# Reordering of the per-step work in the layer-1 attention pipeline on the Tensor, Vector and Scalar engines

A Trainium2 kernel in raw Bass, reviewed for correctness before it was run.

## The reference

~~~python
import numpy as np
import jax
import jax.numpy as jnp
def _softmax(x, axis=-1):
    return jax.nn.softmax(x, axis=axis)
def _gelu(x):
    return jax.nn.gelu(x, approximate=True)
def _silu(x):
    return jax.nn.silu(x)
def _sigmoid(x):
    return jax.nn.sigmoid(x)
def _layernorm(x, axis=-1, eps=1e-05):
    m = jnp.mean(x, axis=axis, keepdims=True)
    v = jnp.var(x, axis=axis, keepdims=True)
    return (x - m) / jnp.sqrt(v + eps)
def _scatter_add(tgt, idx, src, axis=0):
    return tgt.at[idx].add(src)
def _segment_sum(src, seg, n):
    return jax.ops.segment_sum(src, seg, n)
kernel_name = 'mk_recurrent_d2_jaxref_r8_880052'
def setup_inputs(seed: int=0):
    np.random.seed(seed)
    _w = jnp.asarray
    def _L0_attn_setup():
        import math
        import jax, jax.numpy as jnp
        import numpy as np
        H = 32
        NOPE = 64
        ROPE = 64
        VD = 128
        QHD = NOPE + ROPE
        KVR = 32
        EPS = 1e-06
        def _yarn_cos_sin(seq_len, dim=ROPE, base=10000.0, factor=128.0, beta_fast=32.0, beta_slow=1.0, orig_max=1024, mscale=1.0, mscale_all_dim=1.0):
            def corr_dim(r):
                return dim * math.log(orig_max / (r * 2 * math.pi)) / (2 * math.log(base))
            low = max(math.floor(corr_dim(beta_fast)), 0)
            high = min(math.ceil(corr_dim(beta_slow)), dim - 1)
            hi = high + 0.001 if low == high else float(high)
            ramp = np.clip((np.arange(dim // 2, dtype=np.float32) - low) / (hi - low), 0.0, 1.0)
            inv_freq_mask = 1.0 - ramp
            freq_extra = 1.0 / base ** (np.arange(0, dim, 2, dtype=np.float32) / dim)
            freq_inter = freq_extra / factor
            inv_freq = freq_inter * (1.0 - inv_freq_mask) + freq_extra * inv_freq_mask
            t = np.arange(seq_len, dtype=np.float32)
            freqs = np.outer(t, inv_freq)
            emb = np.concatenate([freqs, freqs], axis=-1)
            def gm(s, m):
                return 1.0 if s <= 1 else 0.1 * m * math.log(s) + 1.0
            ms = gm(factor, mscale) / gm(factor, mscale_all_dim)
            return (jnp.asarray(np.cos(emb) * ms), jnp.asarray(np.sin(emb) * ms))
        def _rmsnorm(x, w, eps=EPS):
            var = jnp.mean(jnp.square(x), axis=-1, keepdims=True)
            return x * jax.lax.rsqrt(var + eps) * w
        def _deinterleave(x):
            d = x.shape[-1]
            x = x.reshape(*x.shape[:-1], d // 2, 2)
            return jnp.concatenate([x[..., 0], x[..., 1]], axis=-1)
        def _rotate_half(x):
            d = x.shape[-1] // 2
            return jnp.concatenate([-x[..., d:], x[..., :d]], axis=-1)
        def _apply_rope(x, cos, sin):
            return x * cos + _rotate_half(x) * sin
        key = jax.random.key(seed)
        ks = jax.random.split(key, 6)
        B, S, D = (1, 256, 512)
        std = 0.02
        return {'x': jax.random.normal(ks[0], (B, S, D), dtype=jnp.float32), 'wq_a': jax.random.normal(ks[1], (128, D), dtype=jnp.float32) * std, 'q_a_ln_w': jnp.ones((128,), dtype=jnp.float32), 'wq_b': jax.random.normal(ks[2], (H * QHD, 128), dtype=jnp.float32) * std, 'wkv_a': jax.random.normal(ks[3], (KVR + ROPE, D), dtype=jnp.float32) * std, 'kv_a_ln_w': jnp.ones((KVR,), dtype=jnp.float32), 'wkv_b': jax.random.normal(ks[4], (H * (NOPE + VD), KVR), dtype=jnp.float32) * std, 'wo': jax.random.normal(ks[5], (D, H * VD), dtype=jnp.float32) * std}
    _L0_attn_in = _L0_attn_setup()
    def _L0_ffn_setup():
        import jax, jax.numpy as jnp
        import numpy as np
        IMAGE_START_POS = 34
        Q_START = IMAGE_START_POS + 72 + 1
        Q_END = -1
        LORA_ALPHA = 32
        LORA_RANK = 16
        SCALING = LORA_ALPHA / LORA_RANK
        key = jax.random.key(seed)
        ks = jax.random.split(key, 7)
        B_, S, D, O, E, R = (4, 256, 512, 512, 8, LORA_RANK)
        s = 0.02
        return {'x': jax.random.normal(ks[0], (B_, S, D), jnp.float32), 'W': jax.random.normal(ks[1], (O, D), jnp.float32) * s, 'b': jax.random.normal(ks[2], (O,), jnp.float32) * s, 'A': jax.random.normal(ks[3], (E, R, D), jnp.float32) * s, 'B': jax.random.normal(ks[4], (E, O, R), jnp.float32) * s, 'router_W': jax.random.normal(ks[5], (E, D), jnp.float32) * s, 'router_b': jax.random.normal(ks[6], (E,), jnp.float32) * s}
    _L0_ffn_in = _L0_ffn_setup()
    def _L1_attn_setup():
        import jax, jax.numpy as jnp
        import numpy as np
        B, C, L = (64, 64, 512)
        key = jax.random.key(seed)
        x = jax.random.normal(key, (B, C, L), dtype=jnp.float32)
        return {'x': x}
    _L1_attn_in = _L1_attn_setup()
    def _L1_ffn_setup():
        import jax, jax.numpy as jnp
        import numpy as np
        H, F, E, K = (512, 800, 8, 2)
        B, S = (1, 64)
        key = jax.random.key(seed)
        k0, k1, k2, k3, k4 = jax.random.split(key, 5)
        x = jax.random.normal(k0, (B, S, H), dtype=jnp.float32)
        gate_w = jax.random.normal(k1, (E, H), dtype=jnp.float32) * 0.02
        w1 = jax.random.normal(k2, (E, F, H), dtype=jnp.float32) * 0.02
        w3 = jax.random.normal(k3, (E, F, H), dtype=jnp.float32) * 0.02
        w2 = jax.random.normal(k4, (E, H, F), dtype=jnp.float32) * 0.02
        return {'x': x, 'gate_w': gate_w, 'w1': w1, 'w2': w2, 'w3': w3}
    _L1_ffn_in = _L1_ffn_setup()
    _d = {'L0_attn_x': _L0_attn_in['x'], 'L0_attn_wq_a': _L0_attn_in['wq_a'], 'L0_attn_q_a_ln_w': _L0_attn_in['q_a_ln_w'], 'L0_attn_wq_b': _L0_attn_in['wq_b'], 'L0_attn_wkv_a': _L0_attn_in['wkv_a'], 'L0_attn_kv_a_ln_w': _L0_attn_in['kv_a_ln_w'], 'L0_attn_wkv_b': _L0_attn_in['wkv_b'], 'L0_attn_wo': _L0_attn_in['wo'], 'L0_ffn_W': _L0_ffn_in['W'], 'L0_ffn_b': _L0_ffn_in['b'], 'L0_ffn_A': _L0_ffn_in['A'], 'L0_ffn_B': _L0_ffn_in['B'], 'L0_ffn_router_W': _L0_ffn_in['router_W'], 'L0_ffn_router_b': _L0_ffn_in['router_b'], 'L1_ffn_gate_w': _L1_ffn_in['gate_w'], 'L1_ffn_w1': _L1_ffn_in['w1'], 'L1_ffn_w2': _L1_ffn_in['w2'], 'L1_ffn_w3': _L1_ffn_in['w3']}
    _x0 = _d['L0_attn_x']
    _d['L0_attn_x'] = jax.random.normal(jax.random.fold_in(jax.random.key(seed), 1), (8, 256, 512), dtype=_x0.dtype)
    del _x0
    return _d
def reference(L0_attn_x, L0_attn_wq_a, L0_attn_q_a_ln_w, L0_attn_wq_b, L0_attn_wkv_a, L0_attn_kv_a_ln_w, L0_attn_wkv_b, L0_attn_wo, L0_ffn_W, L0_ffn_b, L0_ffn_A, L0_ffn_B, L0_ffn_router_W, L0_ffn_router_b, L1_ffn_gate_w, L1_ffn_w1, L1_ffn_w2, L1_ffn_w3):
    def _L0_attn_ref(x, wq_a, q_a_ln_w, wq_b, wkv_a, kv_a_ln_w, wkv_b, wo):
        import math
        import jax, jax.numpy as jnp
        import numpy as np
        H = 32
        NOPE = 64
        ROPE = 64
        VD = 128
        QHD = NOPE + ROPE
        KVR = 32
        EPS = 1e-06
        def _yarn_cos_sin(seq_len, dim=ROPE, base=10000.0, factor=128.0, beta_fast=32.0, beta_slow=1.0, orig_max=1024, mscale=1.0, mscale_all_dim=1.0):
            def corr_dim(r):
                return dim * math.log(orig_max / (r * 2 * math.pi)) / (2 * math.log(base))
            low = max(math.floor(corr_dim(beta_fast)), 0)
            high = min(math.ceil(corr_dim(beta_slow)), dim - 1)
            hi = high + 0.001 if low == high else float(high)
            ramp = np.clip((np.arange(dim // 2, dtype=np.float32) - low) / (hi - low), 0.0, 1.0)
            inv_freq_mask = 1.0 - ramp
            freq_extra = 1.0 / base ** (np.arange(0, dim, 2, dtype=np.float32) / dim)
            freq_inter = freq_extra / factor
            inv_freq = freq_inter * (1.0 - inv_freq_mask) + freq_extra * inv_freq_mask
            t = np.arange(seq_len, dtype=np.float32)
            freqs = np.outer(t, inv_freq)
            emb = np.concatenate([freqs, freqs], axis=-1)
            def gm(s, m):
                return 1.0 if s <= 1 else 0.1 * m * math.log(s) + 1.0
            ms = gm(factor, mscale) / gm(factor, mscale_all_dim)
            return (jnp.asarray(np.cos(emb) * ms), jnp.asarray(np.sin(emb) * ms))
        def _rmsnorm(x, w, eps=EPS):
            var = jnp.mean(jnp.square(x), axis=-1, keepdims=True)
            return x * jax.lax.rsqrt(var + eps) * w
        def _deinterleave(x):
            d = x.shape[-1]
            x = x.reshape(*x.shape[:-1], d // 2, 2)
            return jnp.concatenate([x[..., 0], x[..., 1]], axis=-1)
        def _rotate_half(x):
            d = x.shape[-1] // 2
            return jnp.concatenate([-x[..., d:], x[..., :d]], axis=-1)
        def _apply_rope(x, cos, sin):
            return x * cos + _rotate_half(x) * sin
        B, S, D = x.shape
        m = 0.1 * 1.0 * math.log(128.0) + 1.0
        softmax_scale = QHD ** (-0.5) * m * m
        q = _rmsnorm(x @ wq_a.T, q_a_ln_w) @ wq_b.T
        q = q.reshape(B, S, H, QHD)
        q_nope, q_pe = (q[..., :NOPE], q[..., NOPE:])
        ckv_kpe = x @ wkv_a.T
        ckv, k_pe = (ckv_kpe[..., :KVR], ckv_kpe[..., KVR:])
        kv = _rmsnorm(ckv, kv_a_ln_w) @ wkv_b.T
        kv = kv.reshape(B, S, H, NOPE + VD)
        k_nope, v = (kv[..., :NOPE], kv[..., NOPE:])
        cos, sin = _yarn_cos_sin(S)
        q_pe = _apply_rope(_deinterleave(q_pe), cos[None, :, None, :], sin[None, :, None, :])
        k_pe = _apply_rope(_deinterleave(k_pe), cos[None, :, :], sin[None, :, :])
        q_full = jnp.concatenate([q_nope, q_pe], axis=-1)
        k_full = jnp.concatenate([k_nope, jnp.broadcast_to(k_pe[:, :, None, :], (B, S, H, ROPE))], axis=-1)
        scores = jnp.einsum('bqhd,bkhd->bhqk', q_full, k_full) * softmax_scale
        causal = jnp.tril(jnp.ones((S, S), dtype=bool))
        scores = jnp.where(causal[None, None], scores, jnp.finfo(scores.dtype).min)
        attn = jax.nn.softmax(scores, axis=-1)
        out = jnp.einsum('bhqk,bkhd->bqhd', attn, v).reshape(B, S, H * VD)
        return out @ wo.T
    def _L0_ffn_ref(x, W, b, A, B, router_W, router_b):
        import jax, jax.numpy as jnp
        import numpy as np
        IMAGE_START_POS = 34
        Q_START = IMAGE_START_POS + 72 + 1
        Q_END = -1
        LORA_ALPHA = 32
        LORA_RANK = 16
        SCALING = LORA_ALPHA / LORA_RANK
        x_q = x[:, Q_START:Q_END, :]
        q = x_q.mean(axis=1)
        logits = q @ router_W.T + router_b
        routing = jax.nn.softmax(logits, axis=-1)
        base = x @ W.T + b
        t = jnp.einsum('bsd,erd->bser', x, A)
        lora = jnp.einsum('bser,eor,be->bso', t, B, routing) * SCALING
        return base + lora
    def _L1_attn_ref(x):
        import jax, jax.numpy as jnp
        import numpy as np
        B, C, L = (64, 64, 512)
        b, c, l = x.shape
        q = jnp.transpose(x, (2, 0, 1))
        scale = jnp.asarray(c, x.dtype) ** 0.5
        scores = jnp.einsum('lnc,lmc->lnm', q, q) / scale
        prob = jax.nn.softmax(scores, axis=-1)
        msg = jnp.einsum('lnm,lmc->lnc', prob, q)
        return x + jnp.transpose(msg, (1, 2, 0))
    def _L1_ffn_ref(x, gate_w, w1, w2, w3):
        import jax, jax.numpy as jnp
        import numpy as np
        H, F, E, K = (512, 800, 8, 2)
        B, S = (1, 64)
        b, s, h = x.shape
        xt = x.reshape(-1, h)
        T = xt.shape[0]
        logits = xt @ gate_w.T
        probs = jax.nn.softmax(logits, axis=-1)
        top_vals, top_idx = jax.lax.top_k(probs, K)
        top_vals = top_vals / jnp.sum(top_vals, axis=-1, keepdims=True)
        w_full = jnp.zeros((T, E), dtype=xt.dtype).at[jnp.arange(T)[:, None], top_idx].add(top_vals)
        h1 = jnp.einsum('th,efh->tef', xt, w1)
        h3 = jnp.einsum('th,efh->tef', xt, w3)
        act = jax.nn.silu(h1) * h3
        expert_out = jnp.einsum('tef,ehf->teh', act, w2)
        y = jnp.einsum('te,teh->th', w_full, expert_out)
        return y.reshape(b, s, h)
    x = L0_attn_x
    xn = _layernorm(x, axis=-1)
    s = _L0_attn_ref(xn, L0_attn_wq_a, L0_attn_q_a_ln_w, L0_attn_wq_b, L0_attn_wkv_a, L0_attn_kv_a_ln_w, L0_attn_wkv_b, L0_attn_wo)
    g = _silu(_L0_ffn_ref(xn, L0_ffn_W, L0_ffn_b, L0_ffn_A, L0_ffn_B, L0_ffn_router_W, L0_ffn_router_b))
    x = x + s * g
    xn = _layernorm(x, axis=-1)
    s = _L1_attn_ref(xn)
    g = _silu(_L1_ffn_ref(xn, L1_ffn_gate_w, L1_ffn_w1, L1_ffn_w2, L1_ffn_w3))
    x = x + s * g
    return x
_drawn_inputs = setup_inputs
def setup_inputs(seed=0):
    import zlib
    import numpy as np
    out = dict(_drawn_inputs(seed))
    spreads = {'L0_attn_q_a_ln_w': (1.0, 0.6), 'L0_attn_kv_a_ln_w': (1.0, 0.6)}
    factors = {'L0_attn_wq_a': 8.0,
     'L0_attn_wq_b': 8.0,
     'L0_attn_wkv_a': 6.703,
     'L0_attn_wkv_b': 6.364,
     'L0_attn_wo': 7.035,
     'L0_ffn_W': 7.728,
     'L0_ffn_b': 8.0,
     'L0_ffn_A': 8.0,
     'L0_ffn_B': 8.0,
     'L0_ffn_router_W': 8.0,
     'L0_ffn_router_b': 8.0,
     'L1_ffn_gate_w': 8.0,
     'L1_ffn_w1': 8.0,
     'L1_ffn_w2': 8.0,
     'L1_ffn_w3': 8.0}
    for name, (base, spread) in spreads.items():
        noise = np.random.default_rng([zlib.crc32(name.encode()), seed]).standard_normal(out[name].shape)
        drawn = base * np.exp(spread * noise) if base else spread * noise
        out[name] = jnp.asarray(drawn.astype(out[name].dtype))
    for name, factor in factors.items():
        out[name] = (out[name] * factor).astype(out[name].dtype)
    return out
~~~

## The kernel before

This version passed the check below.

Parts that the change does not touch are left out, as marked.

~~~python
import math
from contextlib import ExitStack
import numpy as np
import concourse.bass as bass
from concourse import mybir
F32 = mybir.dt.float32
F32R = mybir.dt.float32r
BF16 = mybir.dt.bfloat16
I32 = mybir.dt.int32
ALU = mybir.AluOpType
ACT = mybir.ActivationFunctionType
AX = mybir.AxisListType
ds = bass.ds
P = 128
NB, SEQ, D = 8, 256, 512
NT = NB * SEQ // P
KT_PER_D = D // P
H, NOPE, ROPE, VD, KVR, QR = 32, 64, 64, 128, 32, 128
KC = ROPE + KVR
QKW = QR + KC
NE, RANK = 8, 16
E, FF = 8, 800
FT = FF // P
FR = FF - FT * P
MSCALE = 0.1 * math.log(128.0) + 1.0
SCALE = (NOPE + ROPE) ** -0.5 * MSCALE * MSCALE
LORA_SCALE = 2.0
MEAN_FROM, MEAN_TO = 107, 255
LN_EPS, RMS_EPS = 1e-5, 1e-6
BIG = -1.0e30
HIGH, LOW = 0, 1
PASSES = ((HIGH, HIGH), (HIGH, LOW), (LOW, HIGH))
NBLK = 2 * NB * SEQ // P + E - 1
PT_RING = 8
CONSTS = {}
# ... lines 36 to 40 left out
NCONST = _at
LAYER1_AT, LAYER2_AT = CONSTS["causal"][0], CONSTS["same_l"][0]
W13 = KT_PER_D * 2 * FF
SLOT = W13 + (FT + 1) * D
CHUNK = 2 * FF
CHUNKS = ([(k * 2 * FF, P, 2 * FF) for k in range(KT_PER_D)] +
          [(W13 + t * D, P, FT // 2 * D) for t in (0, FT // 2)] + [(W13 + FT * D, 3 * FR, D)])
REST_LOW = slice(0, FR)
REST_ALOW = slice(2 * FR, 3 * FR)
def shape_constants():
# ... lines 51 to 75 left out
    put("earlier_e", np.tile((e[None, :] < e[:, None]).reshape(1, -1), (P, 1)))
    put("tile_starts", np.tile([-1] + [P * k for k in range(1, 16)], (P, 1)))
    put("block_ids", np.tile(np.arange(NBLK), (P, 1)))
# ... lines 79 to 90 left out
def build(nc, a, out):
    with ExitStack() as ctx:
        s = Stages(nc, ctx, a, out)
        def sb(scope, name, shape, dt=F32):
            return scope.enter_context(nc.sbuf_tensor(name, shape, dt))
# ... lines 96 to 107 left out
        s.bank = [ctx.enter_context(nc.psum_tensor(f"bank{i}", [P, 1024], F32)) for i in range(4)]
        s.x1 = nc.dram_tensor("x_after_layer1", [NB * SEQ, D], F32, kind="Internal").ap()
        s.gates = nc.dram_tensor("gates", [NB * SEQ, D], F32, kind="Internal").ap()
        s.gates_stored = s.sem("gates_stored")
        s.messages = nc.dram_tensor("layer2_attention", [NB * SEQ, D], F32, kind="Internal").ap()
        s.xs = nc.dram_tensor("rows_by_expert", [NBLK * P, D], F32, kind="Internal").ap()
        s.ys = nc.dram_tensor("results_by_row", [NBLK * P, D], F32, kind="Internal").ap()
# ... lines 115 to 148 left out
class Stages:
# ... lines 150 to 153 left out
    def psum(self, i):
        return self.bank[i // 2][:, 512 * (i % 2):512 * (i % 2) + 512]
    def const(self, name, pattern=None, **k):
        at, n = CONSTS[name]
        v = self.C[:, at - self.C_from:at - self.C_from + n]
        return v.rearrange(pattern, **k) if pattern else v
    def sem(self, name):
        return self.ctx.enter_context(self.nc.semaphore(name))
# ... lines 162 to 172 left out
def first_projections(s):
# ... lines 174 to 184 left out
    W = s.carve(KT_PER_D, D)
    A = s.carve(KT_PER_D, P)
    B = s.carve(D)
# ... lines 188 to 199 left out
    GROUPS = ((0, 1), (1, 3), (3, 6), (6, 11), (11, 16))
# ... lines 201 to 215 left out
    with nc.Block() as block:
# ... lines 217 to 249 left out
        def _(act):
# ... lines 251 to 266 left out
            def fold_leaves(i):
                act.wait_ge(foldo, i + 1)
                nc.scalar.activation(s.Wo[:, HIGH, i], psum(6 + i % 2), ACT.Copy).then_inc(foldo_out, 1)
            junks = Chain(act, junk_done)
            turn_out(0)
            for t in range(NT):
                if t + 1 < NT:
                    turn_out(t + 1)
                if t == 2:
                    act.wait_ge(rope_in, 16)
                    nc.scalar.activation(wq[:, HIGH, :, 0:ROPE], rope_raw, ACT.Copy).then_inc(rope_high, 1)
                act.wait_ge(qka_out, t + 1)
                if t:
# ... lines 280 to 292 left out
        def _(dve):
# ... lines 294 to 299 left out
            for g, (t0, t1) in enumerate(GROUPS):
# ... lines 301 to 306 left out
                step.wait()
                v.tensor_scalar(mv[:, q, 1], mv[:, q, 1], LN_EPS, None, ALU.add).then_inc(var_ready, 1)
                if g + 1 < len(GROUPS):
                    statistics(g + 1)
# ... lines 311 to 318 left out
            for g in range(2):
                dve.wait_ge(foldq_out, g + 1)
                v.tensor_tensor(wq[:, LOW, 16 * g:16 * g + 16, ROPE:KC], psum(4 + g).rearrange("p (h c) -> p h c", h=16),
                                wq[:, HIGH, 16 * g:16 * g + 16, ROPE:KC], ALU.subtract).then_inc(foldq_low, 1)
            def fold_rest(i):
                dve.wait_ge(foldo_out, i + 1)
                v.tensor_tensor(s.Wo[:, LOW, i], psum(6 + i % 2), s.Wo[:, HIGH, i], ALU.subtract).then_inc(foldo_low, 1)
            dve.wait_ge(means, 1)
            v.tensor_copy(qm[0:NB], psum(6)[0:NB]).then_inc(means_out, 1)
# ... lines 328 to 331 left out
            step.then(v.tensor_reduce(m8[0:NB], lg[0:NB], AX.X, ALU.max))
            v.tensor_scalar(m8[0:NB], m8[0:NB], -1.0, None, ALU.mult).then_inc(logits_out, 2)
            dve.wait_ge(exps, 1)
            step.then(v.reciprocal(sm8[0:NB], sm8[0:NB]))
# ... lines 336 to 340 left out
            for t in range(NT):
                ps = psum(2 + t % 2)
                dve.wait_ge(lo_done, t + 1)
                if t >= 2:
                    dve.wait_ge(gate_done, t - 1)
                v.tensor_scalar(tT[:, t % 2], ps[:, 256:256 + P], rt[:, t // 2:t // 2 + 1], None,
                                ALU.mult).then_inc(tT_ready, 1)
                v.tensor_copy(s.QKA[:, t], ps[:, 0:QKW]).then_inc(qka_out, 1)
                if t == 3:
                    dve.wait_ge(rope_high, 1)
                    v.tensor_tensor(wq[:, LOW, :, 0:ROPE], rope_raw, wq[:, HIGH, :, 0:ROPE],
                                    ALU.subtract).then_inc(foldq_low, 1)
                dve.wait_ge(gate_done, t + 1)
                v.tensor_tensor(XN[:, t], psum(4 + t % 2), bias, ALU.add).then_inc(gate_out, 1)
# ... lines 355 to 428 left out
def rsqrt_refined(v, step, r, root, x):
    step.then(v.reciprocal(r, root))
    step.then(v.tensor_tensor(root, r, r, ALU.mult))
    step.then(v.tensor_tensor(root, root, x, ALU.mult))
    step.then(v.tensor_scalar(root, root, -0.5, 1.5, ALU.mult, ALU.add))
    step.then(v.tensor_tensor(r, r, root, ALU.mult))
def normalise_latents(s):
    nc, sem, psum, const, ident = s.nc, s.sem, s.psum, s.const, s.ident
    QKA = s.QKA
# ... lines 438 to 449 left out
    with nc.Block() as block:
# ... lines 451 to 459 left out
        def _(dve):
# ... lines 461 to 471 left out
            for g in range(4):
                dve.wait_ge(tq, 4 + g + 1)
                v.tensor_scalar(s.KT[0:KC, 512 * g:512 * g + 512], psum(4 + g)[0:KC], SCALE, None, ALU.mult)
        @block.gpsimd
        def _(pool):
# ... lines 477 to 508 left out
def attention(s):
    nc, sem, psum, const, ident = s.nc, s.sem, s.psum, s.const, s.ident
    X = s.X
    s.at = s.keep
    QT = s.carve(2, H, P)
    Pr = s.carve(4, 4, SEQ)
    PT = s.PT
    OT = s.OT
# ... lines 517 to 521 left out
    qs, Wq = s.qs, s.Wq
    nb, sm, rs = s.carve(2, 4), s.carve(2, 4), s.carve(2, 4)
    st, mv = s.carve(6), s.carve(2)
    half = ROPE // 2
    cos = const("cos", "p (k c) -> p k c", k=2)
    sin = const("sin", "p (k c) -> p k c", k=2)
    (scored, bias_ready, expd, summed, normed, chunk_done, roped, q_added, q_turned, q_out, p_turned, p_out,
     k1_turned, k1_out, pv_done, o_out, proj_done, proj_used, x_done, q_staged, q_low, v_staged, x_summed,
     stats_done, o_low) = (sem(n) for n in (
         "scored", "bias_ready", "expd", "summed", "normed", "chunk_done", "roped", "q_added", "q_turned",
         "q_out", "p_turned", "p_out", "k1_turned", "k1_out", "pv_done", "o_out", "proj_done", "proj_used",
         "x_done", "q_staged", "q_low", "v_staged", "x_summed",
         "stats_done", "o_low"))
    gate_in = [sem(f"gate_in{i}") for i in range(2)]
    LAST = NB - 1
    PRO = 8
    def scores_bank(m):
        return s.bank[m % 2]
    def k1_before(m):
        return m - 1 if m < 2 else max(0, m - 9)
    def kw(m):
        return P if m % 16 < 8 else SEQ
    def pt_slot(m, kt):
        return m % 8 if m < 8 else (m % 4) * 2 + kt
    def heads(m):
        u = m % 8
        return [4 * (4 * (u // 4) + ii) + u % 4 for ii in range(4)]
    class PE:
        def __init__(self, pe):
            self.pe = pe
        def chunk(self, b, m, n):
            pe = self.pe
            qt = (m // 8 + 1) % 2
            pe.wait_ge(chunk_free := roped, n + PRO) if not (isinstance(n, int) and n + PRO <= 0) else None
            if m % 8 == 0:
                pe.wait_ge(q_low, 1 if m < 0 else b * 2 + (2 if m == 0 else 3))
            u = m % 8
            for i, (of_q, of_w) in enumerate(PASSES):
# ... lines 560 to 562 left out
        def turn_q(self, b, m, n):
            pe = self.pe
            pe.wait_ge(q_added, n + PRO)
            if not (isinstance(n, int) and n + PRO <= 1):
                pe.wait_ge(q_out, n + PRO - 1)
            if m >= 0 and not (isinstance(b, int) and b == 0 and k1_before(m) <= 0):
                pe.wait_ge(k1_out, b * 8 + k1_before(m))
            for hh in range(4):
                last = nc.tensor.transpose(psum(4)[0:KC, P * hh:P * hh + P], qtok[:, (m - 1) % 2, hh], ident)
            last.then_inc(q_turned, 1)
        def score(self, b, m, n):
            pe = self.pe
            qt, u = m // 8, m % 8
            pe.wait_ge(q_out, b * 16 + 8 * qt + 4 * (u // 4 + 1))
            if not (isinstance(n, int) and n < 2):
                pe.wait_ge(expd, n - 1)
            w = kw(m)
            ps = scores_bank(m)
            for hh, h in enumerate(heads(m)):
                nc.tensor.matmul(ps[:, w * hh:w * hh + w], QT[0:KC, qt, h], s.KT[0:KC, ds(b * SEQ, w)],
                                 start=True, stop=False, skip_group_check=True)
                last = nc.tensor.matmul(ps[:, w * (hh + 1) - P:w * (hh + 1)], s.identb[:, :], s.maskb[:, :],
                                        start=False, stop=True, skip_group_check=True)
            last.then_inc(scored, 1)
        def turn_p(self, m, n, kt):
            pe = self.pe
            pe.wait_ge(normed, n + 1)
            if kt == 0 and not (isinstance(n, int) and n < 1):
                pe.wait_ge(p_out, n)
            for hh in range(4):
                last = nc.tensor.transpose(psum(5 - kt)[:, P * hh:P * hh + P],
                                           Pr[:, m % 4, hh, P * kt:P * kt + P], ident)
            last.then_inc(k1_turned if kt else p_turned, 1)
        def values(self, b, g, n):
            pe = self.pe
            last_m = 4 * g + 3
            pe.wait_ge(p_out, n + 1)
            if kw(last_m) == SEQ:
                pe.wait_ge(k1_out, b * 8 + (last_m - 8) + 1)
            if not (isinstance(n, int) and n < 4):
                pe.wait_ge(o_low, b * 4 + g)
            if g == 0:
                pe.wait_ge(v_staged, b + 1)
            tiles = kw(last_m) // P
            for kt in range(tiles):
                for j in range(4):
                    last = nc.tensor.matmul(psum(7)[32 * j:32 * j + 32], cks[:, kt], PT[:, pt_slot(4 * g + j, kt)],
                                            start=(kt == 0), stop=(kt == tiles - 1))
            last.then_inc(pv_done, 1)
        def project(self, b, qt):
            pe = self.pe
            pe.wait_ge(o_low, b * 4 + 2 * qt + 2)
            for p, (of_o, of_w) in enumerate(PASSES):
                for i in range(8):
                    last = nc.tensor.matmul(psum(6), OT[:, of_o, P * i:P * i + P], s.Wo[:, of_w, i],
                                            start=(p == 0 and i == 0), stop=(p == 2 and i == 7))
            last.then_inc(proj_done, 1)
    def last_entry(b):
        return isinstance(b, int) and b >= LAST
    def chunk_here(b, m, live):
        return live and not (last_entry(b) and m >= 8)
    def chunk_turned(b, m, live):
        return live and not (last_entry(b) and m >= 9)
    def chunks_before(b, m, n, live):
        return n + PRO if not last_entry(b) or (b == LAST and m <= 8) else 16 * NB
    def parts(b, m, first):
        def behind(lag):
            if m - lag >= 0:
                return b, m - lag
            return None if first else (b - 1, m - lag + 16)
        return behind
    def pe_step(pe, b, m, first=False, live=True):
        n = b * 16 + m
        w = PE(pe)
        behind = parts(b, m, first)
        if m in (5, 13) and not (first and m == 5) or (not live and m == 3):
            bb, qt = (b - 1, 1) if m in (5, 3) else (b, 0)
            pe.wait_ge(roped, chunks_before(b, m, n, live))
            w.project(bb, qt)
        if live:
            w.score(b, m, n)
            if chunk_here(b, m, live):
                if m in (5, 13) and not (first and m == 5):
                    pe.wait_ge(proj_used, b * 2 if m == 5 else b * 2 + 1)
                w.chunk(b, m, n)
        three = behind(3)
        if three and (live or m < 3) and three[1] % 4 == 3:
            w.values(three[0], three[1] // 4, n - 3)
        two = behind(2)
        if two and (live or m < 2):
            if kw(two[1]) == SEQ:
                if last_entry(b) and (b > LAST or m > 10):
                    pe.wait_ge(k1_out, two[0] * 8 + two[1] - 8)
                else:
                    pe.wait_ge(q_out, min(n + PRO - 1, 16 * NB) if last_entry(b) else n + PRO - 1)
                w.turn_p(two[1], n - 2, 1)
            w.turn_p(two[1], n - 2, 0)
        if chunk_turned(b, m, live):
            w.turn_q(b, m, n)
    def dve_step(dve, b, m, first=False, live=True):
        v = nc.vector
        n = b * 16 + m
        behind = parts(b, m, first)
        if m == 3 and live:
            if not first:
                dve.wait_ge(pv_done, b * 4)
            v.tensor_copy(cks, s.KR[:, ds(b * 2, 2), ROPE:KC]).then_inc(v_staged, 1)
        tile = None
        if m in (5, 13) and not (first and m == 5) or (not live and m == 3):
            tile = b * 2 - 1 if m in (5, 3) else b * 2
            dve.wait_ge(proj_done, tile + 1)
            if not (isinstance(tile, int) and tile == 0):
                dve.wait_ge(x_done, tile)
                dve.wait_ge(stats_done, tile * 3)
            dve.wait_ge(gate_in[0 if m == 13 else 1], b * 16 + 16 if m == 13 else b * 16)
            v.tensor_tensor(x_new, psum(6), gate[:, 0 if m == 13 else 1], ALU.mult).then_inc(proj_used, 1)
            dve.wait_ge(proj_used, tile + 1)
            v.tensor_tensor(x_new, X[:, ds(tile, 1)].rearrange("p t n -> p (t n)"), x_new, ALU.add).then_inc(x_summed, 1)
        if live:
            par, w = m % 2, kw(m)
            dve.wait_ge(scored, n + 1)
            v.tensor_reduce(nb[:, par], scores_bank(m)[:, 0:4 * w].rearrange("p (h k) -> p h k", h=4), AX.X,
                            ALU.max, negate=True).then_inc(bias_ready, 1)
            if chunk_here(b, m, live):
                rope(dve, b, m, n)
            if m in (1, 9) and not last_entry(b):
                tile = b * 2 + (2 if m == 1 else 3)
                dve.wait_ge(q_staged, tile + 1)
                v.tensor_tensor(qs[:, LOW, m // 9], s.QAT[:, ds(tile, 1)].rearrange("p t n -> p (t n)"),
                                qs[:, HIGH, m // 9], ALU.subtract).then_inc(q_low, 1)
                tile = None
        one = behind(1)
        if one and (live or m < 1):
            dve.wait_ge(expd, n)
            if not (isinstance(n, int) and n < 3):
                dve.wait_ge(normed, n - 2)
            v.reciprocal(rs[:, one[1] % 2], sm[:, one[1] % 2]).then_inc(summed, 1)
        two = behind(2)
        if two and (live or m < 2):
            dve.wait_ge(p_turned, n - 1)
            v.tensor_copy(PT[:, pt_slot(two[1], 0)], psum(5)).then_inc(p_out, 1)
        three = behind(3)
        if three and (live or m < 3) and three[1] % 4 == 3:
            dve.wait_ge(o_out, three[0] * 4 + three[1] // 4 + 1)
            half_of = slice(4 * P * (three[1] // 4 % 2), 4 * P * (three[1] // 4 % 2 + 1))
            v.tensor_tensor(OT[:, LOW, half_of], psum(7), OT[:, HIGH, half_of], ALU.subtract).then_inc(o_low, 1)
        if tile is not None:
            dve.wait_ge(x_summed, tile + 1)
            v.bn_stats(st, x_new).then_inc(stats_done, 1)
            dve.wait_ge(stats_done, tile * 3 + 1)
            dve.nop(nofuse=True)
            v.bn_aggr(mv, st).then_inc(stats_done, 1)
            dve.wait_ge(stats_done, tile * 3 + 2)
            v.tensor_copy(s.mv[:, ds(tile, 1)].rearrange("p t n -> p (t n)"), mv).then_inc(stats_done, 1)
    def rope(dve, b, m, n):
        v = nc.vector
        par, k = m % 2, (m // 8 + 1) % 2
        q = psum(6)[:, 0:4 * KC].rearrange("p (h c) -> p h c", h=4)
        dve.wait_ge(chunk_done, n + PRO + 1)
        if not (isinstance(n, int) and n + PRO < 2):
            dve.wait_ge(q_turned, n + PRO - 1)
        def over_h(table):
            return table.unsqueeze(1).broadcast_to([P, 4, table.shape[-1]])
        v.tensor_tensor(qtok[:, par], q, over_h(cos[:, k]), ALU.mult)
        v.tensor_tensor(qrot[:, par, :, 0:half], q[:, :, half:ROPE], over_h(sin[:, k, 0:half]), ALU.mult)
        v.tensor_tensor(qrot[:, par, :, half:ROPE], q[:, :, 0:half], over_h(sin[:, k, half:ROPE]),
                        ALU.mult).then_inc(roped, 1)
    def act_step(act, b, m, first=False, live=True):
        sc = nc.scalar
        n = b * 16 + m
        behind = parts(b, m, first)
        two = behind(2)
        if two and (live or m < 2) and kw(two[1]) == SEQ:
            act.wait_ge(k1_turned, two[0] * 8 + two[1] - 8 + 1)
            sc.activation(PT[:, pt_slot(two[1], 1)], psum(4), ACT.Copy).then_inc(k1_out, 1)
        if live:
            if m == 1 and not last_entry(b):
                act.wait_ge(chunk_done, b * 16 + PRO)
                sc.activation(qs[:, HIGH, 0], s.QAT[:, ds(b * 2 + 2, 1)].rearrange("p t n -> p (t n)"),
                              ACT.Copy).then_inc(q_staged, 1)
            if m == 9 and not last_entry(b):
                act.wait_ge(chunk_done, b * 16 + PRO + 8)
                sc.activation(qs[:, HIGH, 1], s.QAT[:, ds(b * 2 + 3, 1)].rearrange("p t n -> p (t n)"),
                              ACT.Copy).then_inc(q_staged, 1)
            par, w = m % 2, kw(m)
            act.wait_ge(bias_ready, n + 1)
            for hh in range(4):
                last = sc.activation(Pr[:, m % 4, hh, 0:w], scores_bank(m)[:, w * hh:w * hh + w], ACT.Exp,
                                     bias=nb[:, par, hh:hh + 1], accum_out=sm[:, par, hh:hh + 1])
            last.then_inc(expd, 1)
            if chunk_turned(b, m, live):
                q_leaves(act, m, n)
        three = behind(3)
        if three and (live or m < 3) and three[1] % 4 == 3:
            act.wait_ge(pv_done, three[0] * 4 + three[1] // 4 + 1)
            hf = three[1] // 4 % 2
            sc.activation(OT[:, HIGH, 4 * P * hf:4 * P * hf + 4 * P], psum(7), ACT.Copy).then_inc(o_out, 1)
        if m in (5, 13) and not (first and m == 5) or (not live and m == 3):
            tile = b * 2 - 1 if m in (5, 3) else b * 2
            act.wait_ge(x_summed, tile + 1)
            nc.scalar.activation(X[:, ds(tile, 1)].rearrange("p t n -> p (t n)"), x_new, ACT.Copy).then_inc(x_done, 1)
    def q_leaves(act, m, n):
        act.wait_ge(q_turned, n + PRO)
        qt, u = ((m - 1) // 8 + 1) % 2, (m - 1) % 8
        nc.scalar.activation(QT[0:KC, qt, 4 * u:4 * u + 4], psum(4)[0:KC].rearrange("p (h q) -> p h q", h=4),
                             ACT.Copy).then_inc(q_out, 1)
    def pool_step(pool, b, m, first=False, live=True):
        g = nc.gpsimd
        n = b * 16 + m
        one = parts(b, m, first)(1)
        if one and (live or m < 1):
            pool.wait_ge(summed, n)
            w = kw(one[1])
            pr = Pr[:, one[1] % 4, :, 0:w]
            g.tensor_tensor(pr, pr, rs[:, one[1] % 2].unsqueeze(2).broadcast_to([P, 4, w]), ALU.mult).then_inc(normed, 1)
        if chunk_here(b, m, live):
            q_sum(pool, m, n)
    def q_sum(pool, m, n):
        pool.wait_ge(roped, n + PRO + 1)
        q = qtok[:, m % 2, :, 0:ROPE]
        nc.gpsimd.tensor_tensor(q, q, qrot[:, m % 2], ALU.add).then_inc(q_added, 1)
    def whole(eng, step):
        for m in range(16):
            step(eng, 0, m, first=True)
        with eng.Fori(1, LAST) as b:
            for m in range(16):
                step(eng, b, m)
        for m in range(16):
            step(eng, LAST, m)
        for m in range(4):
            step(eng, NB, m, live=False)
    with nc.Block() as block:
        @block.tensor
        def _(pe):
            w = PE(pe)
            for m in range(-8, 0):
                w.chunk(0, m, m)
                if m > -8:
                    w.turn_q(0, m, m)
            whole(pe, pe_step)
        @block.vector
        def _(dve):
            for t in range(2):
                dve.wait_ge(q_staged, t + 1)
                nc.vector.tensor_tensor(qs[:, LOW, t], s.QAT[:, t], qs[:, HIGH, t], ALU.subtract).then_inc(q_low, 1)
            for m in range(-8, 0):
                rope(dve, 0, m, m)
            whole(dve, dve_step)
        @block.scalar
        def _(act):
            for t in range(2):
                nc.scalar.activation(qs[:, HIGH, t], s.QAT[:, t], ACT.Copy).then_inc(q_staged, 1)
            for m in range(-7, 0):
                q_leaves(act, m, m)
            whole(act, act_step)
        @block.gpsimd
# ... lines 819 to 850 left out
def low_of(s, c, raw, at0):
    high, low = parts_of(s, c, at0)
    if c == len(CHUNKS) - 1:
        raw, high = raw[REST_LOW], high[REST_LOW]
        low = high
    return s.nc.gpsimd.tensor_tensor(low, raw, high, ALU.subtract)
def across_batch(s):
    nc, sem, psum, const, ident = s.nc, s.sem, s.psum, s.const, s.ident
    X = s.X
    XP = s.carve(2, D, NB)
    XT = s.carve(2, KT_PER_D, 512)
    result = s.result[:, :].rearrange("p (r t c) -> p r t c", r=2, t=NT)
    mv, rs, root = s.mv, s.carve(NT), s.carve(NT)
    g1 = s.carve(KT_PER_D, E)
    zeros = s.carve(D)
# ... lines 866 to 870 left out
    LT = s.carve(NT * P)
    p = s.carve(NT, E)
    top, sums = s.carve(NT), s.carve(NT)
    big1, big2 = s.carve(NT, E, E), s.carve(NT, E, E)
    rank, first, second = s.carve(NT, E), s.carve(NT, E), s.carve(NT, E)
    chosen = s.carve(NT * E // 2, dt=BF16).rearrange("p (t e) -> p t e", e=E)
    within = s.carve(NT, E)
# ... lines 878 to 881 left out
    pr, pt, xg = s.carve(3, 4, P), s.carve(2, 4, P), s.carve(3, 2, 4, P)
    mx, nb, sm, rc = s.carve(2, 4), s.carve(2, 4), s.carve(2, 4), s.carve(2, 4)
    ROUNDS = 8
    INV = 1.0 / math.sqrt(SEQ)
# ... lines 886 to 895 left out
    with nc.Block() as block:
        @block.sync
        def _(sp):
# ... lines 899 to 903 left out
            for c, (at, rows, n) in enumerate(CHUNKS):
                bring_chunk(sp, s, 0, c, s.raw0[:, at:at + n]).then_inc(s.raw0_in, 16)
            for two in range(ROUNDS // 2):
                sp.wait_ge(a_added, 4 * (two + 1))
                sp.dma_start(s.messages[:, P * two:P * two + P].rearrange("(t p) h -> p t h", p=P),
                             result[:, two % 2]).then_inc(s.messages_stored[two], 16)
        @block.gpsimd
        def _(pool):
# ... lines 912 to 919 left out
            for t in range(NT):
                for k in range(2):
                    nc.gpsimd.indirect_dma_start(
                        out=xs, out_offset=bass.IndirectOffsetOnAxis(ap=s.slots[:, t, k:k + 1], axis=0),
                        in_=X[:, t], in_offset=None).then_inc(sorted_, 16)
            pool.wait_ge(sorted_, 16 * 2 * NT)
        @block.scalar
        def _(act):
# ... lines 928 to 952 left out
            for r in range(ROUNDS + 2):
                if r >= 2:
                    bring_p(r - 2)
                if r < ROUNDS:
                    act.wait_ge(a_bias, r + 1)
                    for g in range(4):
                        last = sc.activation(pr[:, r % 3, g], psum(2 + r % 2)[:, P * g:P * g + P], ACT.Exp,
                                             bias=nb[:, r % 2, g:g + 1], scale=INV, accum_out=sm[:, r % 2, g:g + 1])
                    last.then_inc(a_exp, 1)
                    bring_x(r)
        @block.vector
        def _(dve):
            v = nc.vector
            step = Chain(dve, dv)
            by_entry = result.rearrange("p r (b k) c -> p r b k c", k=2)
            v.tensor_scalar(mv[:, :, 1], mv[:, :, 1], LN_EPS, None, ALU.add).then_inc(var_ready, 1)
            dve.wait_ge(std_ready, 1)
            rsqrt_refined(v, step, rs, root, mv[:, :, 1])
            dve.wait_ge(s.x1_stored, 16 * NT)
            for t in range(NT):
                v.tensor_scalar(X[:, t], X[:, t], mv[:, t, 0:1], rs[:, t:t + 1], ALU.subtract,
                                ALU.mult).then_inc(xn_ready, 1)
            dve.wait_ge(consts2_in, 16)
# ... lines 976 to 979 left out
            step.then(v.tensor_reduce(top, p, AX.X, ALU.max))
            v.tensor_tensor(p, p, top.unsqueeze(2).broadcast_to([P, NT, E]), ALU.subtract).then_inc(p_ex, 1)
            dve.wait_ge(p_exd, 1)
            step.then(v.tensor_reduce(sums, p, AX.X, ALU.add))
            step.then(v.reciprocal(sums, sums))
            step.then(v.tensor_tensor(p, p, sums.unsqueeze(2).broadcast_to([P, NT, E]), ALU.mult))
            other = p.unsqueeze(2).broadcast_to([P, NT, E, E])
# ... lines 987 to 992 left out
            step.then(v.tensor_reduce(rank, big1, AX.X, ALU.add))
            v.tensor_scalar(chosen, rank, 2.0, None, ALU.is_lt).then_inc(chosen_ready, 1)
            step(v.tensor_scalar(first, rank, 0.0, None, ALU.is_equal))
            step.then(v.tensor_scalar(second, rank, 1.0, None, ALU.is_equal))
            small1, small2 = big1[:, :, 0], big2[:, :, 0]
            step(v.tensor_tensor(small1, first, p, ALU.mult))
            step.then(v.tensor_tensor(small2, second, p, ALU.mult))
            step(v.tensor_reduce(vals[:, :, 0], small1, AX.X, ALU.add))
            step.then(v.tensor_reduce(vals[:, :, 1], small2, AX.X, ALU.add))
            step.then(v.tensor_tensor(sums, vals[:, :, 0], vals[:, :, 1], ALU.add))
            step.then(v.reciprocal(sums, sums))
            step.then(v.tensor_tensor(s.gatew, vals, sums.unsqueeze(2).broadcast_to([P, NT, 2]), ALU.mult))
            dve.wait_ge(counted, 1)
# ... lines 1006 to 1011 left out
            step.then(v.tensor_reduce(starts, before_e, AX.X, ALU.add))
            step.then(v.tensor_scalar(row_starts, starts, float(P), None, ALU.mult))
            step.then(v.tensor_tensor(within, counts[:, 0:NT], row_starts.unsqueeze(1).broadcast_to([P, NT, E]), ALU.add))
            step(v.tensor_tensor(small1, first, within, ALU.mult))
            step.then(v.tensor_tensor(small2, second, within, ALU.mult))
            step(v.tensor_reduce(slotf[:, :, 0], small1, AX.X, ALU.add))
            step.then(v.tensor_reduce(slotf[:, :, 1], small2, AX.X, ALU.add))
            v.tensor_copy(s.slots, slotf).then_inc(slots_ready, 1)
            for r in range(ROUNDS + 3):
# ... lines 1021 to 1030 left out
                if r < ROUNDS:
# ... lines 1032 to 1034 left out
                    dve.wait_ge(a_maxed, r + 1)
                    v.tensor_scalar(nb[:, r % 2], mx[:, r % 2], -INV, None, ALU.mult).then_inc(a_bias, 1)
                    dve.wait_ge(a_xt, 2 * r + 2)
                    if r >= 3:
                        dve.wait_ge(a_msg, 2 * (r - 2))
                    v.tensor_copy(xg[:, r % 3, 1], psum(5).rearrange("p (g c) -> p g c", g=4)).then_inc(a_xt_v, 1)
                    dve.wait_ge(a_exp, r + 1)
                    v.reciprocal(rc[:, r % 2], sm[:, r % 2]).then_inc(a_recip, 1)
                    dve.wait_ge(a_recip, r + 1)
                    v.tensor_tensor(pr[:, r % 3], pr[:, r % 3], rc[:, r % 2].unsqueeze(2).broadcast_to([P, 4, P]),
# ... lines 1045 to 1049 left out
            step(v.tensor_scalar(s.ready_at, of_block, float(len(CHUNKS)), 1.0, ALU.mult, ALU.add))
            step.then(v.tensor_scalar(odd, of_block, 1.0, None, ALU.is_equal))
            for k in (3.0, 5.0, 7.0):
                step.then(v.scalar_tensor_tensor(out=odd, in0=of_block, scalar=k, in1=odd, op0=ALU.is_equal,
# ... lines 1054 to 1056 left out
        def _(pe):
# ... lines 1058 to 1081 left out
            def count():
# ... lines 1083 to 1092 left out
                last.then_inc(counted, 1)
            def score(r):
                if r >= 2:
                    pe.wait_ge(a_exp, r - 1)
# ... lines 1097 to 1103 left out
            def turn_x(r):
                for k in range(2):
                    if r:
                        pe.wait_ge(a_xt_v if k else a_xt_a, r)
                    for g in range(4):
                        last = tr(psum(4 + k)[:, P * g:P * g + P], by_group[:, k, 4 * r + g], ident)
# ... lines 1110 to 1142 left out
def experts(s):
# ... lines 1144 to 1149 left out
    HF = FF // 2
# ... lines 1151 to 1159 left out
    NCH = len(CHUNKS)
    with nc.Block() as block:
# ... lines 1162 to 1226 left out
        def _(act):
            sc = nc.scalar
            def rows(b, par):
                act.wait_ge(x_turned, b + 1)
                sc.activation(xgT[:, par, HIGH], psum(4), ACT.Copy).then_inc(x_high, 1)
            def silu(b, par, hf):
                act.wait_ge(h_done, b * 2 + hf + 1)
                sc.activation(act_[:, par, HF * hf:HF * hf + HF], psum(2 * hf)[:, 0:HF], ACT.Silu).then_inc(silu_out, 1)
            def turned(b):
                act.wait_ge(a_turned, b)
                sc.activation(actT[:, HIGH, 0:4 * P], psum(5), ACT.Copy).then_inc(a_high, 1)
            def result(b, par, early):
                act.wait_ge(y_done, b + 1)
                if not early:
                    act.wait_ge(y_in[1 - par], b * 8 - 8 if par == 1 else b * 8 - 16)
                sc.activation(y[:, 1 - par], psum(7), ACT.Copy).then_inc(y_out, 1)
                act.wait_ge(y_out, b)
                act.dma_start(ys[ds((b - 1) * P, P), :], y[:, 1 - par]).then_inc(y_in[1 - par], 16)
            def step(b, par, first=False, last=False, early=False):
                silu(b, par, 0)
                if not last:
# ... lines 1248 to 1254 left out
            for c, (at, n_rows, n) in enumerate(CHUNKS):
                if c == KT_PER_D:
                    rows(0, 0)
                sc.activation(parts_of(s, c, 0)[HIGH], s.raw0[0:n_rows, at:at + n], ACT.Copy).then_inc(first_high, 1)
            step(0, 0, first=True)
            step(1, 1, early=True)
# ... lines 1261 to 1269 left out
        def _(dve):
            v = nc.vector
            def rows(b, par):
                dve.wait_ge(x_high, b + 1)
                v.tensor_tensor(xgT[:, par, LOW], psum(4), xgT[:, par, HIGH], ALU.subtract).then_inc(x_low, 1)
            def multiply(b, par, hf):
                dve.wait_ge(silu_out, b * 2 + hf + 1)
# ... lines 1277 to 1284 left out
            def turned(b):
                dve.wait_ge(a_turned, b)
                v.tensor_copy(actT[:, HIGH, 4 * P:6 * P], psum(6)[:, 0:2 * P]).then_inc(a_high_v, 1)
                v.tensor_copy(actT[0:3 * FR, HIGH, 6 * P:7 * P], psum(6)[0:3 * FR, 2 * P:3 * P]).then_inc(a_high_v, 1)
                dve.wait_ge(a_high, b)
                v.tensor_tensor(actT[:, LOW, 0:4 * P], psum(5), actT[:, HIGH, 0:4 * P], ALU.subtract).then_inc(a_low, 1)
                dve.wait_ge(a_high_v, b * 2)
                v.tensor_tensor(actT[:, LOW, 4 * P:6 * P], psum(6)[:, 0:2 * P], actT[:, HIGH, 4 * P:6 * P],
                                ALU.subtract).then_inc(a_low, 1)
                v.tensor_tensor(actT[REST_ALOW, HIGH, 6 * P:7 * P], psum(6)[REST_ALOW, 2 * P:3 * P],
                                actT[REST_ALOW, HIGH, 6 * P:7 * P], ALU.subtract).then_inc(a_low, 1)
            def step(b, par, last=False):
                multiply(b, par, 0)
# ... lines 1298 to 1302 left out
            for c in (0, 2, 3):
                at, _, n = CHUNKS[c]
                high, low = parts_of(s, c, 0)
                dve.wait_ge(first_high, c + 1)
                v.tensor_tensor(low, s.raw0[:, at:at + n], high, ALU.subtract).then_inc(first_low, 1)
            rows(0, 0)
            multiply(0, 0, 0)
# ... lines 1310 to 1318 left out
        def _(pe):
            mm, tr = nc.tensor.matmul, nc.tensor.transpose
            def turn_rows(b, par):
                pe.wait_ge(x_in[par], b * 8 + 16 if par == 0 else b * 8 + 8)
                if not (isinstance(b, int) and b == 0):
                    pe.wait_ge(x_low, b)
# ... lines 1325 to 1327 left out
            def up(b, par, off, hf):
                pe.wait_ge(x_high, b + 1)
                pe.wait_ge(x_low, b + 1)
                if not (isinstance(b, int) and b == 0):
                    pe.wait_ge(act_ready, b * 3 - (0 if hf else 2))
                for w in range(2):
                    for i, (of_x, of_w) in enumerate(PASSES):
# ... lines 1335 to 1391 left out
def combine(s):
    nc, sem, X, S = s.nc, s.sem, s.kept[:, 0], s.kept[:, 1]
    DEEP = 5
# ... lines 1395 to 1446 left out
ROPE_ORDER = np.concatenate([np.arange(0, ROPE, 2), np.arange(1, ROPE, 2)])
def lay_out(i):
# ... lines 1449 to 1455 left out
    r = {
# ... lines 1457 to 1473 left out
        "w2_rest": np.tile(f("L1_ffn_w2").transpose(0, 2, 1)[:, FT * P:], (1, 3, 1)),
    }
    return {k: np.ascontiguousarray(v) for k, v in r.items()}
def kernel(**inputs):
# ... lines 1478 to 1481 left out
    aps = {k: nc.dram_tensor(k, v.shape, mybir.dt.from_np(v.dtype), kind="ExternalInput").ap()
           for k, v in arrays.items()}
    out = nc.dram_tensor("out", (NB * SEQ, D), F32, kind="ExternalOutput").ap()
# ... lines 1485 to 1488 left out
~~~

## The change

The change shortens the critical path of each attention step without changing what is computed. On the Tensor engine, the value products and the second-key transposes move ahead of the next query chunk, so that they fill time while other engines work. On the Vector engine, the reciprocal of the softmax sums opens the step and the low part of the attention output is taken one step later, when its inputs are long ready. On the Scalar engine, the turned queries leave PSUM between the second and third exponential instead of after all four.

~~~diff
--- before.py
+++ after.py
@@ -638,32 +638,54 @@
         if m in (5, 13) and not (first and m == 5) or (not live and m == 3):
             bb, qt = (b - 1, 1) if m in (5, 3) else (b, 0)
             pe.wait_ge(roped, chunks_before(b, m, n, live))
             w.project(bb, qt)
-        if live:
-            w.score(b, m, n)
-            if chunk_here(b, m, live):
-                if m in (5, 13) and not (first and m == 5):
-                    pe.wait_ge(proj_used, b * 2 if m == 5 else b * 2 + 1)
-                w.chunk(b, m, n)
-        three = behind(3)
-        if three and (live or m < 3) and three[1] % 4 == 3:
-            w.values(three[0], three[1] // 4, n - 3)
         two = behind(2)
-        if two and (live or m < 2):
-            if kw(two[1]) == SEQ:
+        two = two if two and (live or m < 2) else None
+        def turn_second_keys():
+            if two and kw(two[1]) == SEQ:
                 if last_entry(b) and (b > LAST or m > 10):
                     pe.wait_ge(k1_out, two[0] * 8 + two[1] - 8)
                 else:
                     pe.wait_ge(q_out, min(n + PRO - 1, 16 * NB) if last_entry(b) else n + PRO - 1)
                 w.turn_p(two[1], n - 2, 1)
+        three = behind(3)
+        def values_here():
+            if three and (live or m < 3) and three[1] % 4 == 3:
+                w.values(three[0], three[1] // 4, n - 3)
+        if live:
+            w.score(b, m, n)
+            values_here()
+            turn_second_keys()
+            if chunk_here(b, m, live):
+                if m in (5, 13) and not (first and m == 5):
+                    pe.wait_ge(proj_used, b * 2 if m == 5 else b * 2 + 1)
+                w.chunk(b, m, n)
+        if not live:
+            values_here()
+            turn_second_keys()
+        if two:
             w.turn_p(two[1], n - 2, 0)
         if chunk_turned(b, m, live):
             w.turn_q(b, m, n)
     def dve_step(dve, b, m, first=False, live=True):
         v = nc.vector
         n = b * 16 + m
         behind = parts(b, m, first)
+        def low_parts():
+            four = behind(4)
+            if four and four[1] % 4 == 3:
+                dve.wait_ge(o_out, four[0] * 4 + four[1] // 4 + 1)
+                half_of = slice(4 * P * (four[1] // 4 % 2), 4 * P * (four[1] // 4 % 2 + 1))
+                v.tensor_tensor(OT[:, LOW, half_of], psum(7), OT[:, HIGH, half_of], ALU.subtract).then_inc(o_low, 1)
+        one = behind(1)
+        if one and (live or m < 1):
+            dve.wait_ge(expd, n)
+            if not (isinstance(n, int) and n < 3):
+                dve.wait_ge(normed, n - 2)
+            v.reciprocal(rs[:, one[1] % 2], sm[:, one[1] % 2]).then_inc(summed, 1)
+        if not live:
+            low_parts()
         if m == 3 and live:
             if not first:
                 dve.wait_ge(pv_done, b * 4)
             v.tensor_copy(cks, s.KR[:, ds(b * 2, 2), ROPE:KC]).then_inc(v_staged, 1)
@@ -690,23 +712,14 @@
                 dve.wait_ge(q_staged, tile + 1)
                 v.tensor_tensor(qs[:, LOW, m // 9], s.QAT[:, ds(tile, 1)].rearrange("p t n -> p (t n)"),
                                 qs[:, HIGH, m // 9], ALU.subtract).then_inc(q_low, 1)
                 tile = None
-        one = behind(1)
-        if one and (live or m < 1):
-            dve.wait_ge(expd, n)
-            if not (isinstance(n, int) and n < 3):
-                dve.wait_ge(normed, n - 2)
-            v.reciprocal(rs[:, one[1] % 2], sm[:, one[1] % 2]).then_inc(summed, 1)
+        if live:
+            low_parts()
         two = behind(2)
         if two and (live or m < 2):
             dve.wait_ge(p_turned, n - 1)
             v.tensor_copy(PT[:, pt_slot(two[1], 0)], psum(5)).then_inc(p_out, 1)
-        three = behind(3)
-        if three and (live or m < 3) and three[1] % 4 == 3:
-            dve.wait_ge(o_out, three[0] * 4 + three[1] // 4 + 1)
-            half_of = slice(4 * P * (three[1] // 4 % 2), 4 * P * (three[1] // 4 % 2 + 1))
-            v.tensor_tensor(OT[:, LOW, half_of], psum(7), OT[:, HIGH, half_of], ALU.subtract).then_inc(o_low, 1)
         if tile is not None:
             dve.wait_ge(x_summed, tile + 1)
             v.bn_stats(st, x_new).then_inc(stats_done, 1)
             dve.wait_ge(stats_done, tile * 3 + 1)
@@ -746,13 +759,13 @@
                               ACT.Copy).then_inc(q_staged, 1)
             par, w = m % 2, kw(m)
             act.wait_ge(bias_ready, n + 1)
             for hh in range(4):
+                if hh == 2 and chunk_turned(b, m, live):
+                    q_leaves(act, m, n)
                 last = sc.activation(Pr[:, m % 4, hh, 0:w], scores_bank(m)[:, w * hh:w * hh + w], ACT.Exp,
                                      bias=nb[:, par, hh:hh + 1], accum_out=sm[:, par, hh:hh + 1])
             last.then_inc(expd, 1)
-            if chunk_turned(b, m, live):
-                q_leaves(act, m, n)
         three = behind(3)
         if three and (live or m < 3) and three[1] % 4 == 3:
             act.wait_ge(pv_done, three[0] * 4 + three[1] // 4 + 1)
             hf = three[1] // 4 % 2
~~~

## The check

The check is the build for the chip, then a run in the instruction-level simulator with its race detector on. The run must end, and the outputs must be finite and agree with the reference within bounds. The ways it can end:

A. it passes
B. a data race: two accesses to the same memory (SBUF, PSUM or DRAM) that nothing orders, a PSUM bank conflict among them
C. a semaphore race: a wait that different increments can meet, or an increment or clear that is not ordered with a wait and can change what the wait sees
D. deadlock or hang: instructions wait on each other for ever, whether the build finds the cycle, the simulator stops, or the run times out
E. NaN or inf turns up in an output or on the way
F. wrong values: finite, but they differ from the reference by more than the check allows
G. a read of memory that was never written or still holds another tile's data, or an access out of bounds
H. the build refuses the kernel: no space, an operand or instruction that the hardware rules do not allow, or a check of the builder such as low-precision accumulation
I. the chip stops the program with an error

## The review, before the run

Notation: PE(n), DVE(n), ACT(n) and Pool(n) are each engine's step n = 16b + m.

**Deadlock, the main risk of a reorder.**
- `q_leaves` now sits inside the exponentials, so `expd` for step n needs `turn_q(n)`, which is the end of PE(n).
- `turn_q(n)` needs `q_added` n+8 (Pool(n-1)), `q_out` n+7 (ACT(n-1)), and `k1_out`. The last comes from the copy that opens ACT(n), fed by PE(n)'s second-key transposes, which are issued earlier.
- The earlier PE(n) work needs `expd` n-1 (ACT(n-2)), `p_out` n-2 and `normed` n-1 (DVE(n-1), Pool(n-1)), and `roped` n+8 (DVE(n-1)).
- At m = 5 and 13, `chunk` also waits on `proj_used`. DVE(n) supplies it after its reciprocal, which waits `expd` n (ACT(n-1)), and after `project`, which opens PE(n).
- The exponentials need `reduce(n)`, which needs only `score(n)` and, at m = 5 and 13, `project`. Nothing in PE(n) waits for `expd` n+1. No cycle.
- DVE at m = 1 and 9 waits `q_staged` from ACT(n), ahead of its exponentials. At m = 1 that needs PE's second-key transposes, now before `chunk`, which need only step n-1 work. Safe.

**`o_low`, one step later.**
- `low_parts` fires at m = 7, 11, 15 and the next entry's 3. `values` runs at 6, 10, 14 and the next 2, waiting `o_low` b*4+g. At m = 10 it needs the count from step 7; at the next 2 it needs step 15.
- `project` at 13 needs b*4+2 (step 11). At 5 it needs the previous entry's fourth (step 3).
- In the tail, `behind(4)` at m = 3 is (LAST, 15). `if not live: low_parts()` precedes the wait on `proj_done`, so `project` gets its 32nd `o_low`. Tail steps 0 to 2 map to 12, 13 and 14 and do nothing. In the first entry, `behind(4)` is None below m = 4.

**PSUM banks.**
- Bank 4: second-key transposes wait `q_out` n+7, so `q_leaves(n-1)` has read the bank. `turn_q(n)` waits `k1_before`: at m = 10 one copy, at m = 0 b*8-1. In the last entry, m = 10 waits min(129, 128) = 128, which `q_leaves` reaches at m = 8; later steps wait on the preceding `k1_out`.
- Bank 5: `p_out` n-2 before the next turn. Unchanged.
- Bank 6: `roped` before a chunk or projection, `proj_used` before the chunk after one. The tail projection follows the 32nd `o_low`, which is later in DVE order than the multiply at m = 13.
- Bank 7: the DVE read waits `o_out`, so it cannot meet ACT's read; the next `values` waits `o_low`.
- Score banks: `score(n)` still waits for `exp(n-2)`.

**SBUF reuse.**
- `PT`: m = 12 overwrites slots 0 and 1 at step 14, where `values` g = 2 reads all eight. `values_here()` still precedes both transposes whose semaphores release the writers. The same holds at the next m = 2.
- `OT`: high g = 2 is written after `pv_done` from step 14, behind `project` at 13 in PE order; the low half follows through `o_out`.
- `sm` and `nb`: `exp(n+1)` waits `bias_ready` n+2, later than the reciprocal in DVE(n). `reduce(n)` follows `expd` n, so the old `nb` has been read.
- `rs`: `normed` n-2 is kept before the rewrite.
- `Pr`: slot n%4 returns at n+4, after `score(n+4)`, behind the turns in PE(n+2).
- `cks`: `pv_done` b*4 before the copy, `v_staged` b+1 before use.
- `QT`: the score of a step is ahead of `turn_q` in PE order, so the earlier leaving overwrites nothing still unread.

**Counts, shapes, numerics.** Every increment still happens once per step or group, from the same engine. The prologue's 7 `q_out` and 8 `roped` are untouched. Operands and arithmetic are identical, so the values cannot move.

Least trusted place: `q_leaves` between the exponentials, because it ties DVE(n+1)'s first wait to the end of PE(n). The trace above closes it.

Chances: A 0.90, B 0.03, C 0.01, D 0.04, E 0.003, F 0.01, G 0.003, H 0.003, I 0.001.

Forecast: A.

## The result

The version passed the check. It also gave the right result on a Trainium2 chip.

## An earlier try

An earlier version of this change failed with a data race:

~~~text
RaceCondition: Single-core race (core 0)
WRITE(probs_t) without proper synchronization with prior op READ(probs_t) which is PE instruction #771, but this WRITE is only synchronized with PE instructions through #763.
Prior Instruction I-1744 :  PE Matmult out=[dt.float32@bank3_set+512:[[1024, 32], [1, 512]]] in=[dt.float32@probs_t_set+512:[[4096, 128], [1, 512]], dt.float32@room_set+19264:[[20640, 128], [1, 32]]] start_tensor_calc=False stop_tensor_calc=True tile_size=(128, 32) tile_position=(0, 0) 
Current Instruction I-4004 : ACT Activation wait:S[k1_turned]>=5 out=[dt.float32@probs_t_set+512:[[4096, 128], [1, 512]]] in=[dt.float32@bank2_set:[[1024, 128], [1, 512]], 0, 1, 0] func=ActivationFunctionType.Copy  update:S[k1_out]++1
~~~

From that version to this one:

~~~diff
--- before.py
+++ after.py
@@ -642,29 +642,32 @@
         two = behind(2)
         two = two if two and (live or m < 2) else None
         def turn_second_keys():
             if two and kw(two[1]) == SEQ:
                 if last_entry(b) and (b > LAST or m > 10):
                     pe.wait_ge(k1_out, two[0] * 8 + two[1] - 8)
                 else:
                     pe.wait_ge(q_out, min(n + PRO - 1, 16 * NB) if last_entry(b) else n + PRO - 1)
                 w.turn_p(two[1], n - 2, 1)
+        three = behind(3)
+        def values_here():
+            if three and (live or m < 3) and three[1] % 4 == 3:
+                w.values(three[0], three[1] // 4, n - 3)
         if live:
             w.score(b, m, n)
+            values_here()
             turn_second_keys()
             if chunk_here(b, m, live):
                 if m in (5, 13) and not (first and m == 5):
                     pe.wait_ge(proj_used, b * 2 if m == 5 else b * 2 + 1)
                 w.chunk(b, m, n)
-        three = behind(3)
-        if three and (live or m < 3) and three[1] % 4 == 3:
-            w.values(three[0], three[1] // 4, n - 3)
         if not live:
+            values_here()
             turn_second_keys()
         if two:
             w.turn_p(two[1], n - 2, 0)
         if chunk_turned(b, m, live):
             w.turn_q(b, m, n)
     def dve_step(dve, b, m, first=False, live=True):
         v = nc.vector
         n = b * 16 + m
         behind = parts(b, m, first)
~~~

## Which parts matter

Each of these was run through the same check:

- the change without its part at lines 694 to 699 (from `one = behind(1)`) of the kernel before: failed with a data race ("RaceCondition: Single-core race (core 0) / WRITE(room) without proper synchronization with prior op READ(room) which is Pool instruction #26, but this WRITE is only synchronized with Pool instructions through #24. / Prior Instruction I-4557 :  PL TensorTensor wait:S[summed]>=1 out=[dt.float32@room_set+13856:[[20640, 128], [256, 4], [1, 128]]] in=[dt.float32@room_set+13856:[[20640, 128], [256, 4], [1, 128]], dt.float32@room_set+19824:[[20640, 128], [1, 4], [0, 128]]] op=AluOpType.mult  update:S[normed]++1")
- the change without its part at lines 704 to 708 (from `three = behind(3)`) of the kernel before: failed with a data race ("RaceCondition: Single-core race (core 0) / WRITE(out_latent_parts) without proper synchronization with prior op WRITE(out_latent_parts) which is DVE instruction #236, but this WRITE is only synchronized with DVE instructions through #234. / Prior Instruction I-3148 : DVE TensorTensor wait:S[o_out]>=1 out=[dt.float32r@out_latent_parts_set+1024:[[2048, 128], [1, 512]]] in=[dt.float32@bank3_set+512:[[1024, 128], [1, 512]], dt.float32r@out_latent_parts_set:[[2048, 128], [1, 512]]] op=AluOpType.subtract  update:S[o_low]++1")

## Why

**PT slots, settled by the earlier try.** `pt_slot` gives m = 12 the slots (12%4)*2 = 0 for kt 0 and 1 for kt 1. At step 14, `values` with g = 2 reads slots 0 to 7, which hold m = 8 to 11. In the same step `two` is m = 12, whose copies overwrite slots 0 and 1.

The Scalar copy into slot 1 waits only on `k1_turned`. So the PE order has to put the value products ahead of the transposes that raise it. This version does so with `w.score(b, m, n)`, `values_here()`, `turn_second_keys()`.

The earlier try had `turn_second_keys()` ahead of the value products, and it raced. The wait `k1_turned >= 5` solves two[0]*8 + two[1] - 8 + 1 = 5, so b = 0 and m = 12. The offset `probs_t_set+512` is slot 1. The prior matmul, with stop set, writing `bank3_set+512` at tile position (0, 0), is the kt = 1 product for j = 0. The kt = 0 copy stayed safe, because `w.turn_p(two[1], n - 2, 0)` was behind the value products in both versions.

**The moved reciprocal.** It must run once per step, because Pool's `pool.wait_ge(summed, n)` counts it. The first run with a part left out kept the old reciprocal beside the new one and also dropped `if live: low_parts()`. It failed against the Pool multiply that waits `summed >= 1`, which is Pool step 1. The report does not print the writing instruction. By the code, the second reciprocal of step 1 rewrites `rs` after the first has released Pool, and the guard `dve.wait_ge(normed, n - 2)` is skipped below n = 3.

**The moved low part.** The second run kept the old block as well, so each half of `OT[:, LOW]` was written twice. The report names the write with `o_out >= 1`, which is g = 0 at step 6. The later write, by the code, is `low_parts` at step 7. Both are on the Vector engine and no semaphore stands between them. In the passing version each half has one writer, and `o_low` rises once per group.

**The delay of one step.** The increments fall at steps 7, 11, 15 and the next 3. `values` at steps 10, 14 and the next 2 needs those of 7, 11 and 15. `project` at 13 needs that of 11, and at 5 that of 3. In the tail, DVE reaches `low_parts()` before `dve.wait_ge(proj_done, tile + 1)`, and PE's `project` waits for `o_low` 28+2+2 = 32. With the call behind that wait, DVE would wait for `proj_done` and PE for `o_low`, for ever (not run).

**Leaves between the exponentials.** ACT(n) now needs `turn_q(n)`, the last work of PE(n), before it can raise `expd` n+1. PE(n) waits directly for `expd` n-1; through `proj_used` at m = 5 and 13, which DVE(n) raises, and through `k1_out` from the copy in ACT(n), it stands behind `expd` n at the latest. DVE(n) opens with `expd` n, which ACT(n-1) raises. The second-key copy that `turn_q` may wait for comes first in ACT(n), and its transposes come before `chunk` and `turn_q` in PE(n). The chain therefore comes back to `expd` n or earlier and closes no cycle, which agrees with the run that ended.

**What is not settled.** Both runs with a part left out create duplicates. They show that an old site cannot stay beside its new one, not that each new place is the only safe one. The hunk with `q_leaves` has no run of its own, and no speed is shown.

## On a chip

The version also gave the right result on a Trainium2 chip, by the result shown. The Trainium skill's page "PSUM — Partial Sum Buffer" says that two engines on one bank and quadrant at once raise an error and can give wrong data; the check counts a PSUM bank conflict as a data race. In the code, the two readers of `psum(7)` are kept apart within a group by the wait on `o_out`, and the next group's value products wait for `o_low`.

## The review in hindsight

The forecast was right. The step that decided it is the PT line: "m = 12 overwrites slots 0 and 1 at step 14, where `values` g = 2 reads all eight. `values_here()` still precedes both transposes whose semaphores release the writers." That is the ordering the earlier try lacked, at the same step and slot.

The `o_low` paragraph, with its counts per step and the tail's 32nd increment, also closed a real danger.

One statement is loose: "The exponentials need `reduce(n)`, which needs only `score(n)` and, at m = 5 and 13, `project`." After the change the reduction also stands behind `dve.wait_ge(expd, n)` and, from n = 3, `dve.wait_ge(normed, n - 2)`, because the reciprocal now opens the step. Both refer to earlier steps, and the closing remark on DVE(n+1)'s first wait covers the first, so the conclusion stands.

## What to carry to other kernels

When work is reordered within an in-order engine, list the semaphores raised by each moved instruction and ask which buffers their waiters overwrite. An unchanged wait can stop covering an earlier read once the instruction that signals it moves ahead of that read, and the clash may occur at a single step of the period, so work out the slot numbers. When work moves from one place to another, check that the old place is gone: in both runs with a part left out, the leftover duplicated the work and the check reported a data race.
